# A change to a kernel

A Trainium2 kernel in raw Bass for eight cores. Each change is traced through the code before it is run; then its result is given, and at the end why.

## The inputs

From the reference program:

~~~python
kernel_name = 'mk_macaron_d2_jaxref_r8_d034b1'
~~~

The reference program's inputs, by name, type and shape, before any split over the cores:

~~~text
L0_attn_x: float32 [8, 256, 128]
L0_attn_Wqkv: float32 [384, 128]
L0_attn_Wproj: float32 [128, 128]
L0_attn_bproj: float32 [128]
L0_ffn_norm_g: float32 [128]
L0_ffn_norm_b: float32 [128]
L0_ffn_slot_g: float32 [128]
L0_ffn_slot_b: float32 [128]
L0_ffn_scale: float32 [1]
L0_ffn_slot_embeds: float32 [16, 64, 128]
L0_ffn_Wg: float32 [16, 128, 256]
L0_ffn_bg: float32 [16, 256]
L0_ffn_Wu: float32 [16, 128, 256]
L0_ffn_bu: float32 [16, 256]
L0_ffn_Wd: float32 [16, 256, 128]
L0_ffn_bd: float32 [16, 128]
L1_attn_Wq: float32 [128, 128]
L1_attn_Wk: float32 [128, 128]
L1_attn_Wv: float32 [128, 128]
L1_attn_Wo: float32 [128, 128]
L1_attn_bo: float32 [128]
L1_attn_proj: float32 [16, 32, 8]
L1_ffn_w1_w: float32 [512, 128]
L1_ffn_w1_s: float32 [512]
L1_ffn_w2_w: float32 [512, 128]
L1_ffn_w2_s: float32 [512]
L1_ffn_h1_w: float32 [512, 512]
L1_ffn_h1_s: float32 [512]
L1_ffn_h2_w: float32 [512, 512]
L1_ffn_h2_s: float32 [512]
L1_ffn_w3_w: float32 [128, 512]
L1_ffn_w3_s: float32 [128]
~~~

## The kernel

This version passes the check below. Parts that the changes do not touch are left out, as marked.

~~~python
from contextlib import ExitStack
import concourse.bass as bass
import concourse.mybir as mybir
import numpy as np
ALU = mybir.AluOpType
ACT = mybir.ActivationFunctionType
F32 = mybir.dt.float32
F32R = mybir.dt.float32r
BF16 = mybir.dt.bfloat16
I32 = mybir.dt.int32
U16 = mybir.dt.uint16
AX_X = mybir.AxisListType.X
AX_XY = mybir.AxisListType.XY
P = 128
CORES, SEQ, D = 8, 256, 128
PER = SEQ // P
EXPERTS, SLOTS, FE = 16, 64, 256
NSLOT = EXPERTS * SLOTS
ST = NSLOT // P
BANKS_L = ST // 2
UP_BIAS, UP = 4 * FE, 6 * FE
DOWN_BIAS, DOWN = 4 * D, 5 * D
UP_LOADS = ((0, 4), (4, 6), (6, 8))
DOWN_LOADS = ((0, 4), (4, 8))
LOADS = (("up", 0), ("up", 1), ("up", 2), ("down", 0), ("down", 1))
HEADS, HD = 16, 8
FEAT = 32
HF = HEADS * FEAT
FG = HF // P
HG = HEADS // FG
QK_BANKS = ((0, 6), (1, 3))
NORM_BANK = (3, 0)
KEY_ORDER = (1, 0)
PHI_BANK = ((0, 1), (4, 5))
VA = HG * HD + HG
HID = 512
HK = HID // P
# ... lines 38 to 44 stand in the diff
MIXTURE_TILES = 13568
SLOT_BANK = ((2, 6), (3, 7))
DISP_BANK = (4, 5, 6, 4)
# ... lines 48 to 57 stand in the diff
LN_TOTALS = dict(moments=2 * PER, var=PER, rstd=PER, z=PER, zturned=PER)
# ... lines 59 to 65 stand in the diff
TOTALS = {"m1": MOE_TOTALS, "f1": FFN_TOTALS}
EARLY = {}
LATE = {}
def columns(table, parts):
    at = 0
    for name, width in parts:
        table[name] = slice(at, at + width)
        at += width
    return at
# ... lines 75 to 79 left out
def build(nc, ins, out):
    with ExitStack() as ctx:
        def sb(name, shape, dtype=F32, scope=ctx):
            return scope.enter_context(nc.sbuf_tensor(name, shape, dtype))
        sems = {}
        def sem(name):
            stage, _, what = name.partition("_")
            if stage in ("m0", "m1", "f0", "f1") and what != "x":
                name = f"{stage[0]}_{what}"
            if name not in sems:
                sems[name] = ctx.enter_context(nc.semaphore(name))
            return sems[name]
# ... lines 92 to 94 left out
        def reached(name, value):
            return sem(name), value + earlier(name)
# ... lines 97 to 107 left out
        ident_r = sb("ident_r", [P, P], F32R)
# ... lines 109 to 111 left out
        z = {st: sb(f"z_{st}", [P, PER, D]) for st in STAGES}
        bn = {st: sb(f"bn_{st}", [P, PER, 6]) for st in STAGES}
        mom = {st: sb(f"mom_{st}", [P, PER, 2]) for st in STAGES}
        var = {st: sb(f"var_{st}", [P, PER]) for st in STAGES}
        rstd = {st: sb(f"rstd_{st}", [P, PER]) for st in STAGES}
        x_bias = sb("x_bias", [P, 2, PER, D])
        w3_half = sb("w3_half", [P, D])
        den_rows = sb("den_rows", [1, P + D + HEADS])
        qk_feat = sb("qk_feat", [P, 2, HF])
# ... lines 121 to 127 stand in the diff
        slot_col = sb("slot_col", [P, 2])
        slot_stat = sb("slot_stat", [P, ST, 8])
        slot_r = sb("slot_r", [P, 2, ST])
        moe = ExitStack()
# ... lines 132 to 138 stand in the diff
        negmax_s = sb("negmax_s", [P, ST], F32, moe)
        zsum_s = sb("zsum_s", [P, ST], F32, moe)
        rz_s = sb("rz_s", [P, ST], F32, moe)
# ... lines 142 to 150 stand in the diff
        la = ExitStack()
        la_zt = sb("la_zt", [P, SEQ], F32, la)
        la_v = sb("la_v", [P, PER, D + 2], F32, la)
        la_exp = sb("la_exp", [P, 2, SEQ], F32, la)
        la_min = sb("la_min", [P, 2, SEQ], F32, la)
        la_feat = sb("la_feat", [P, 2, SEQ], F32, la)
        la_kv = sb("la_kv", [P, D + HEADS], F32, la)
        la_den = sb("la_den", [P, PER, HEADS], F32, la)
# ... lines 159 to 176 left out
        sb("mixture_tiles", [P, MIXTURE_TILES], F32, beyond)
        experts = ExitStack()
        w_up = sb("w_up", [P, ST, UP], F32, experts)
        w_down = sb("w_down", [P, ST, DOWN], F32, experts)
# ... lines 181 to 187 left out
        act_lo = sb("act_lo", [P, 2, HK, SEQ], F32R, ffn)
        ffn.close()
        beyond.close()
        ps = ctx.enter_context(nc.psum_tensor("ps", [P, 8, 512], F32))
        block = ctx.enter_context(nc.Block())
        def half(i):
            return slice(i * P, i * P + P)
        def lt(name):
            return late[:, LATE[name]]
        def early_col(name):
            return early[:, EARLY[name]]
        slot_rows = disp[:].rearrange("p k i n -> p (k i n)")[:, 0:NSLOT].rearrange("p (t d) -> p t d", t=ST)
        SH = ST // 2
        def rows_of(h, engine):
            return [h * SH + j for j in range(SH) if ROWS_BY[h][j] == engine]
        @block.sync
        def _(sp):
            for h in range(2):
                sp.dma_start(slot_rows[:, h * SH:h * SH + SH, :].rearrange("p t d -> p (t d)"), ins["slot_embeds"][h])\
                    .then_inc(sem(f"ld_slots{h}"), 16)
            sp.dma_start(norm_rows[:], ins["norm_rows"]).then_inc(sem("ld_rows"), 16)
            for part, n in LOADS:
                dst, (a, b) = (w_up, UP_LOADS[n]) if part == "up" else (w_down, DOWN_LOADS[n])
# ... lines 211 to 218 left out
        def _(pool):
# ... lines 220 to 223 left out
            def affine_rows(st):
                gain, bias = (norm_rows[:, k * D:k * D + D].unsqueeze(1).broadcast_to([P, PER, D]) for k in range(2))
                if st == "m0":
# ... lines 227 to 229 left out
                pool.tensor_tensor(z_gained[:], z[st][:], gain, ALU.mult).then_inc(sem(f"{st}_affine"), 1)
                pool.wait_ge(*reached(f"{st}_affine", 1))
                pool.tensor_tensor(z_full[:], z_gained[:], bias, ALU.add).then_inc(sem(f"{st}_z_full"), 1)
            def with_bias(st, k, name):
# ... lines 234 to 236 left out
                pool.tensor_tensor(x_bias[:, k], x[:], lt(name).unsqueeze(1).broadcast_to([P, PER, D]), ALU.add)\
# ... lines 238 to 243 left out
            def slot_deviation(h):
                pool.wait_ge(sem("slot_var"), h + 1)
                cut = slice(h * SH, h * SH + SH)
                pool.tensor_tensor(slot_r[:, 1, cut], slot_r[:, 0, cut], half_power[:, 0:SH], ALU.pow).then_inc(sem("slot_rstd"), 1)
            def slot_norms(h):
                pool.wait_ge(sem("slot_shift"), h + 1)
                for t in rows_of(h, "P"):
                    pool.tensor_scalar(slot_rows[:, t, :], slot_rows[:, t, :], slot_r[:, 1, t:t + 1], slot_stat[:, t, 0:1], ALU.mult, ALU.add)\
# ... lines 252 to 254 left out
            pool.tensor_tensor(rstd["m0"][:], var["m0"][:], half_power[:, 0:PER], ALU.pow).then_inc(sem("m0_rstd"), PER)
            slot_norms(0)
            slot_deviation(1)
            affine_rows("m0")
            pool.wait_ge(sem("ld_late"), 16)
            pool.dma_start(ffw_hi[:], ins["ffw"][:, 0:H2]).then_inc(sem("ffw_hi"), 16)
# ... lines 261 to 263 left out
            reciprocal_deviation("m1")
            affine_rows("m1")
# ... lines 266 to 270 left out
            rows = fa_phi[:, 0, :].rearrange("p (h m) -> p h m", m=FEAT)
            pool.tensor_tensor(rows, rows, fa_shift[:, 0, :].unsqueeze(2).broadcast_to([P, HEADS, FEAT]), ALU.subtract).then_inc(sem("fa_subP"), 1)
            reciprocal_deviation("f1")
        @block.tensor
        def _(pe):
            def turn(dst, src):
                return pe.transpose(dst, src, ident)
            def keep_clock(bank, n):
                for _ in range(n):
                    pe.matmul(ps[:, bank, :], zeros[:, 0:P], zeros[:], start=True, stop=True, skip_group_check=True)
            def turn_tokens(st, banks):
                for i in range(PER):
                    pe.wait_ge(*reached(f"{st}_z", i + 1))
                    turn(ps[:, banks[i], 0:P], z[st][:, i, :])\
                        .then_inc(sem(f"{st}_zturned"), 1)
            def turn_slot_rows(h):
                for j in range(SH):
                    who = ROWS_BY[h][j]
                    pe.wait_ge(sem(f"slot_norm{who}{h}"), ROWS_BY[h][:j + 1].count(who))
                    mm = turn(ps[:, SLOT_BANK[h][j // 2], half(j % 2)], slot_rows[:, h * SH + j, :])
                    if j % 2:
                        mm.then_inc(sem("slot_turned"), 1)
            def moe_tensor(st):
                if st == "m0":
# ... lines 295 to 299 left out
                    keep_clock(0, WARM["rows"])
# ... lines 301 to 308 left out
                for k in range(BANKS_L):
                    if st == "m0":
# ... lines 311 to 314 left out
                    if st == "m1" and k == 3:
                        pe.wait_ge(sem("qk_feat"), 2)
                    for h in range(2):
                        t = 2 * k + h
                        mm = pe.matmul(ps[:, k, h * SEQ:h * SEQ + SEQ], slot_t[:, half(t)], zt[:],
                                       start=h == 0, stop=False, skip_group_check=True)
                    mm.then_inc(sem(f"{st}_logits"), 1)
                def dispatch_ready(k):
                    pe.wait_ge(*reached(f"{st}_disp_b" if k < 2 else f"{st}_disp_a", k % 2 + 1))
                def turn_dispatch(k):
# ... lines 325 to 327 left out
                    for i in range(PER):
                        for h in range(2):
                            mm = turn(ps[:, DISP_BANK[k], i * SEQ + h * P:i * SEQ + h * P + P], disp_t[:, 2 * k + h, half(i)])
                    mm.then_inc(sem(f"{st}_disp_turned"), 1)
                def slots(k):
# ... lines 333 to 335 left out
                    if k >= 2:
                        pe.wait_ge(*reached(f"{st}_slots_t", k - 1))
                    for i in range(PER):
                        mm = pe.matmul(ps[:, SUM_BANK[k], 0:2 * P], z_full[:, i, :], disp[:, k, i, :], start=i == 0, stop=i == PER - 1)
                    mm.then_inc(sem(f"{st}_slots"), 1)
                turn_dispatch(0)
                turn_dispatch(1)
                turn_dispatch(2)
                slots(0)
                turn_dispatch(3)
                slots(1)
                slots(2)
                pe.wait_ge(*reached(f"{st}_max_part", PER))
                for i in range(PER):
# ... lines 350 to 391 stand in the diff
                    for f in range(2):
# ... lines 393 to 440 stand in the diff
                pe.wait_ge(sem("ld_late"), 16)
                wqkv = lt("wqkv")
                for i in range(PER):
                    pe.wait_ge(sem(f"{st}_zt"), i + 1)
                    pe.matmul(ps[:, 2 + i, 0:D], la_zt[:, half(i)], wqkv[:, D:2 * D], start=True, stop=True).then_inc(sem(f"{st}_keys"), 1)
                pe.matmul(ps[:, 1, 0:SEQ], wqkv[:, 0:D], la_zt[:], start=True, stop=True).then_inc(sem(f"{st}_queries"), 1)
                for i in range(PER):
                    mm = pe.matmul(ps[:, 7, half(i)], la_zt[:, half(i)], wqkv[:, 2 * D:3 * D], start=True, stop=True)
                mm.then_inc(sem(f"{st}_values"), 1)
                pe.wait_ge(sem("den_rows"), 3)
                for i in range(PER):
                    pe.matmul(ps[:, 4 + i, 0:D + HEADS], den_rows[:, 0:P], den_rows[:, P:], start=True, stop=False, skip_group_check=True)
                pe.wait_ge(sem(f"{st}_v"), 1)
                pe.wait_ge(sem("la_ones"), 1)
                for i in range(PER):
                    pe.wait_ge(sem(f"{st}_kfeat"), i + 1)
                    mm = pe.matmul(ps[:, 6, 0:D + 1], la_feat[:, 0, half(i)], la_v[:, i, 0:D + 1], start=i == 0, stop=i == PER - 1)
                mm.then_inc(sem(f"{st}_kv_sums"), 1)
# ... lines 459 to 461 left out
                for i in range(PER):
                    pe.matmul(ps[:, 4 + i, 0:D + HEADS], la_feat[:, 1, half(i)], la_kv[:], start=False, stop=True, skip_group_check=True)\
                        .then_inc(sem(f"{st}_sums"), 1)
                keep_clock(0, WARM["la_sums"])
                for i in range(PER):
                    pe.wait_ge(sem(f"{st}_o"), i + 1)
                    turn(ps[:, 2 + i, 0:P], la_o[:, i, :]).then_inc(sem(f"{st}_oturned"), 1)
                for i in range(PER):
                    pe.wait_ge(sem(f"{st}_ot"), i + 1)
                    pe.matmul(ps[:, 7 * i, 0:D], la_ot[:, half(i)], lt("wproj"), start=True, stop=True).then_inc(sem(f"{st}_projected"), 1)
                for k, bank in QK_BANKS:
                    pe.matmul(ps[:, bank, :], lt("wqk_rows")[:, k * D:k * D + D], lt("proj_bd"), start=True, stop=True).then_inc(sem("qk_feat_ps"), 1)
                keep_clock(1, WARM[st])
            def ffn_tensor(st):
                def network(exact):
# ... lines 477 to 480 left out
                    for o in range(HK):
                        for bank, block in ((o, o), (4 + o, HK + o)):
                            pe.matmul(ps[:, bank, 0:SEQ], w[:, half(block)], view(fz_hi[:]), start=True, stop=False, skip_group_check=True)
                        pe.wait_ge(*reached(f"{st}_zlo", PER))
                        for bank, block, name in ((o, o, "gate"), (4 + o, HK + o, "up")):
                            pe.matmul(ps[:, bank, 0:SEQ], w[:, half(block)], view(fz_lo[:]), start=False, stop=True, skip_group_check=True)\
                                .then_inc(sem(f"{st}_{name}"), 1)
                    for layer in range(2):
                        def product(k, part, o):
                            at = (W12, H1)[layer] + k * HID + o * P
                            return pe.matmul(ps[:, 4 * layer + o, 0:SEQ], w[:, at:at + P], view(part[:, layer, k, :]),
                                             start=k == 0 and part is act_hi, stop=k == HK - 1 and part is act_lo, skip_group_check=True)
# ... lines 493 to 514 left out
                for k in range(HK):
                    pe.wait_ge(*reached(f"{st}_whole2", k + 1))
                    for i in range(PER):
                        mm = pe.matmul(ps[:, i, 0:D], act_whole[:, 2, k, half(i)], ffw[:, H2 + k * D:H2 + k * D + D], start=k == 0, stop=k == HK - 1)
                        if k == HK - 1:
                            mm.then_inc(sem(f"{st}_last"), 1)
                if st != "f1":
                    keep_clock(2, WARM[st])
            def favor_tensor(st):
# ... lines 524 to 526 left out
                def features(a):
                    pe.matmul(ps[:, 4 + a, :], fa_zt[:, half(a % 2)], qk_feat[:, a // 2, :], start=True, stop=True).then_inc(sem(f"{st}_xw"), 1)
                def norms(k):
                    pe.wait_ge(sem(f"{st}_sq"), k + 1)
                    for i in range(PER):
                        for r in range(2):
                            at = i * P + r * 64
                            mm = pe.matmul(ps[r * 64:r * 64 + 64, NORM_BANK[k], i * HEADS:i * HEADS + HEADS], fa_sq[:, k, at:at + 64],
                                           lt("headcols"), start=True, stop=True)
                    mm.then_inc(sem(f"{st}_norms"), 1)
# ... lines 537 to 545 left out
                for i in range(PER):
                    mm = pe.matmul(ps[:, 1, half(i)], fa_zt[:, half(i)], fw[:, 2 * D:3 * D], start=True, stop=True)
                mm.then_inc(sem(f"{st}_vrows"), 1)
# ... lines 549 to 555 left out
                for n, i in enumerate(KEY_ORDER):
                    pe.wait_ge(sem(f"{st}_exp"), n + 1)
                    for g in range(FG):
                        for r in range(2):
                            at = g * P + r * 64
                            mm = pe.matmul(ps[r * 64:r * 64 + 64, 2, g * VA:g * VA + VA], fa_phi[:, i, at:at + 64],
                                           fa_v[:, i, g, :], start=False, stop=n == PER - 1, skip_group_check=True)
                mm.then_inc(sem(f"{st}_kv_sums"), 1)
                for i in range(PER):
                    pe.wait_ge(sem(f"{st}_exp"), PER + i + 1)
                    for g in range(FG):
                        mm = turn(ps[:, PHI_BANK[i][g // 2], half(g % 2)], fa_phi[:, PER + i, half(g)])
                        if g % 2:
                            mm.then_inc(sem(f"{st}_phi_turned"), 1)
                pe.wait_ge(sem(f"{st}_kv"), 1)
                for i in range(PER):
                    for side in range(2):
                        pe.wait_ge(sem(f"{st}_phit{side}"), i + 1)
                    for g in range(FG):
                        for r in range(2):
                            mm = pe.matmul(ps[r * 64:r * 64 + 64, 6 + i, g * VA:g * VA + VA], fa_phit[:, i, g, r * 64:r * 64 + 64], fa_kv[:, g, :],
                                           start=True, stop=True)
                    mm.then_inc(sem(f"{st}_sums"), 1)
                keep_clock(3, WARM["fa_sums"])
                for i in range(PER):
                    pe.wait_ge(sem(f"{st}_o"), i + 1)
                    turn(ps[:, i, 0:P], fa_o[:, i, :]).then_inc(sem(f"{st}_oturned"), 1)
                for i in range(PER):
                    pe.wait_ge(sem(f"{st}_ot"), i + 1)
                    pe.matmul(ps[:, 4 + i, 0:D], fa_ot[:, half(i)], fw[:, 3 * D:4 * D], start=True, stop=True).then_inc(sem(f"{st}_projected"), 1)
# ... lines 586 to 589 left out
        def _(act):
            ffw_low = ffw[:, 0:H2].bitcast(U16).rearrange("p (c h) -> p c h", h=2)[:, :, 0]
            def low_halves(u):
                if u > 0:
                    act.wait_ge(sem("inexact_sum"), u)
                act.activation(differs[:], ffw_low[:, u * LOW:u * LOW + LOW], ACT.Copy, accum_out=inexact_sum[:, u:u + 1])\
                    .then_inc(sem("inexact_sum"), 1)
            def moe_scalar(st):
                def exponentials(k):
                    act.wait_ge(*reached(f"{st}_max_s", k + 1))
                    for h in range(2):
                        t = 2 * k + h
                        act.activation(disp_t[:, t, :], ps[:, k, h * SEQ:h * SEQ + SEQ], ACT.Exp, bias=negmax_s[:, t:t + 1],
                                       accum_out=zsum_s[:, t:t + 1]).then_inc(sem(f"{st}_exp"), 1)
                def dispatch(k):
                    act.wait_ge(*reached(f"{st}_disp_turned", k + 1))
                    act.copy(disp[:, k].rearrange("p i n -> p (i n)"), ps[:, DISP_BANK[k], :]).then_inc(sem(f"{st}_disp_a"), 1)
                def slots_out(k):
                    act.wait_ge(*reached(f"{st}_slots", k + 1))
                    act.copy(slots_t[:, 2 * k * P:2 * k * P + 2 * P], ps[:, SUM_BANK[k], 0:2 * P]).then_inc(sem(f"{st}_slots_t"), 1)
                def combine_weights(k):
                    act.wait_ge(*reached(f"{st}_shifted", k + 1))
                    act.activation(comb[:, 2 * k:2 * k + 2, :].rearrange("p t n -> p (t n)"), ps[:, k, :], ACT.Exp).then_inc(sem(f"{st}_comb"), 1)
                if st == "m0":
# ... lines 614 to 616 left out
                    act.copy(ident_r[:], ident).then_inc(sem("ident_r"), 1)
# ... lines 618 to 626 left out
                def tokens_out(i):
                    act.wait_ge(*reached(f"{st}_zturned", i + 1))
                    act.activation(zt[:, half(i)], ps[:, 4 + i, 0:P], ACT.Identity, bias=early_col("norm_b"), scale=early_col("norm_g"))\
                        .then_inc(sem(f"{st}_zt{i}"), 1)
                if st == "m0":
# ... lines 632 to 639 left out
                for k in range(BANKS_L):
                    exponentials(k)
                dispatch(2)
                slots_out(0)
                dispatch(3)
                slots_out(1)
                slots_out(2)
                slots_out(3)
                for k in range(BANKS_L):
# ... lines 649 to 675 stand in the diff
                    act.preload_act_table(ACT.Exp)
            def linear_attention_scalar(st):
                for i in range(PER):
                    act.wait_ge(sem(f"{st}_zturned"), i + 1)
                    act.copy(la_zt[:, half(i)], ps[:, 7 * i, 0:P]).then_inc(sem(f"{st}_zt"), 1)
                for i in range(PER):
                    act.wait_ge(sem(f"{st}_keys"), i + 1)
                    act.activation(la_exp[:, 0, half(i)], ps[:, 2 + i, 0:D], ACT.Exp).then_inc(sem(f"{st}_kexp"), 1)
# ... lines 684 to 686 left out
                act.copy(la_v[:, :, 0:D], ps[:, 7, 0:SEQ].rearrange("p (i c) -> p i c", i=PER)).then_inc(sem(f"{st}_v"), 1)
                for i in range(PER):
                    act.wait_ge(sem(f"{st}_oturned"), i + 1)
                    act.copy(la_ot[:, half(i)], ps[:, 2 + i, 0:P]).then_inc(sem(f"{st}_ot"), 1)
                act.wait_ge(sem("ld_ffw"), 16)
                for u in range(CHECKS_LA):
                    low_halves(u)
                for k, bank in QK_BANKS:
                    act.wait_ge(sem("qk_feat_ps"), k + 1)
                    act.mul(qk_feat[:, k, :], ps[:, bank, :], QK_SCALE).then_inc(sem("qk_feat"), 1)
            def ffn_scalar(st):
                for i in range(PER):
                    act.wait_ge(*reached(f"{st}_zturned", i + 1))
                    act.copy(fz_hi[:, half(i)], ps[:, 6 + i, 0:P]).then_inc(sem(f"{st}_zhi"), 1)
# ... lines 701 to 704 left out
                def rounded(o):
                    act.wait_ge(*reached(f"{st}_mixed", o + 1))
                    act.copy(act_hi[:, 0, o, :], act_whole[:, 0, o, :]).then_inc(sem(f"{st}_hi0"), 1)
# ... lines 708 to 713 left out
                act.preload_act_table(ACT.Gelu)
                for layer in range(2):
                    for o in range(HK):
                        act.wait_ge(*reached(f"{st}_hidden{layer}", o + 1))
                        scale = scales[:, (2 + layer) * HK + o:(2 + layer) * HK + o + 1]
                        if layer == 0:
                            act.activation(act_hi[:, 1, o, :], ps[:, o, 0:SEQ], ACT.Gelu, scale=scale).then_inc(sem(f"{st}_hi1"), 1)
                        act.activation(act_whole[:, layer + 1, o, :], ps[:, 4 * layer + o, 0:SEQ], ACT.Gelu, scale=scale)\
# ... lines 722 to 724 left out
            def favor_scalar(st):
                for i in range(PER):
                    act.wait_ge(sem(f"{st}_zturned"), i + 1)
                    act.copy(fa_zt[:, half(i)], ps[:, 6 + i, 0:P]).then_inc(sem(f"{st}_zt"), 1)
# ... lines 729 to 733 left out
                act.copy(fa_phi[:, 0, :], ps[:, 4, :]).then_inc(sem(f"{st}_copied"), 1)
                squares(1)
                def exponentials(tiles):
                    for a in tiles:
# ... lines 738 to 742 left out
                for i in range(PER):
                    act.mul(fa_v[:, i, :, 0:HG * HD], ps[:, 1, half(i)].rearrange("p (g d) -> p g d", g=FG), rstd[st][:, i:i + 1])\
# ... lines 745 to 752 left out
                for i in range(PER):
                    act.wait_ge(sem(f"{st}_oturned"), i + 1)
                    act.copy(fa_ot[:, half(i)], ps[:, i, 0:P]).then_inc(sem(f"{st}_ot"), 1)
# ... lines 756 to 760 left out
        def _(dve):
            def normalise(st):
                go = Steps(f"{st}_moments")
                a, b = (1.0 + LN_EPS, LN_EPS * LN_EPS) if st[0] == "m" else (1.0, LN_EPS)
                for i in range(PER):
# ... lines 766 to 772 left out
                    dve.tensor_scalar(var[st][:, i:i + 1], mom[st][:, i, 1:2], a, b, ALU.mult, ALU.add).then_inc(sem(f"{st}_var"), 1)
            def scaled(st):
                for i in range(PER):
                    dve.wait_ge(*reached(f"{st}_rstd", i + 1))
                    dve.tensor_scalar(z[st][:, i, :], x[:, i, :], mom[st][:, i, 0:1], rstd[st][:, i:i + 1], ALU.subtract, ALU.mult)\
                        .then_inc(sem(f"{st}_z"), 1)
            def first_moments():
                go = Steps("m0_moments")
                dve.wait_ge(sem("ld_first"), 16)
                for i in range(PER):
                    dve.bn_stats(bn["m0"][:, i, :], x[:, i, :]).then_inc(*go.step())
                for i in range(PER):
                    dve.wait_ge(go.sem, i + 1)
                    dve.bn_aggr(mom["m0"][:, i, :], bn["m0"][:, i, :]).then_inc(*go.step())
                dve.wait_ge(go.sem, go.n)
                dve.tensor_scalar(var["m0"][:], mom["m0"][:, :, 1], 1.0 + LN_EPS, LN_EPS * LN_EPS, ALU.mult, ALU.add).then_inc(sem("m0_var"), PER)
# ... lines 789 to 792 left out
            def slot_moments(h):
# ... lines 794 to 797 left out
                cut = slice(h * SH, h * SH + SH)
                dve.tensor_scalar(slot_r[:, 0, cut], slot_stat[:, cut, 1], LN_EPS, None, ALU.add).then_inc(sem("slot_var"), 1)
            def slots_turned_out(h):
                dve.wait_ge(sem("slot_turned"), 2 * h + 2)
                dve.wait_ge(sem("slot_col"), 2)
                dve.tensor_scalar(slot_t[:, h * 512 + 2 * P:h * 512 + 512], ps[:, SLOT_BANK[h][1], 0:2 * P], slot_col[:, 0:1], slot_col[:, 1:2],
                                  ALU.mult, ALU.add).then_inc(sem("slot_tV"), 1)
            def token_out(st, i):
                dve.wait_ge(*reached(f"{st}_zturned", i + 1))
                dve.tensor_scalar(zt[:, half(i)], ps[:, 4 + i, 0:P], early_col("norm_g"), early_col("norm_b"), ALU.mult, ALU.add)\
                    .then_inc(sem(f"{st}_zt{i}"), 1)
            def logit_maximum(st, k):
                dve.wait_ge(*reached(f"{st}_logits", k + 1))
                dve.tensor_reduce(negmax_s[:, 2 * k:2 * k + 2], ps[:, k, :].rearrange("p (t n) -> p t n", t=2), AX_X, ALU.max, negate=True)\
                    .then_inc(sem(f"{st}_max_s"), 1)
            def slot_norms(h):
                dve.wait_ge(sem("slot_shift"), h + 1)
                for t in rows_of(h, "V"):
                    dve.tensor_scalar(slot_rows[:, t, :], slot_rows[:, t, :], slot_r[:, 1, t:t + 1], slot_stat[:, t, 0:1], ALU.mult, ALU.add)\
                        .then_inc(sem(f"slot_normV{h}"), 1)
            def slot_shift(h):
                dve.wait_ge(sem("slot_rstd"), h + 1)
                cut = slice(h * SH, h * SH + SH)
                dve.scalar_tensor_tensor(slot_stat[:, cut, 0], slot_stat[:, cut, 0], -1.0, slot_r[:, 1, cut], ALU.mult, ALU.mult)\
                    .then_inc(sem("slot_shift"), 1)
            def slot_columns():
                dve.wait_ge(sem("ld_first"), 16)
                for k, name in enumerate(("slot_g", "slot_b")):
                    dve.tensor_tensor(slot_col[:, k:k + 1], early_col(name), early_col("scale"), ALU.mult).then_inc(sem("slot_col"), 1)
            def moe_vector(st):
                if st == "m0":
# ... lines 829 to 843 left out
                    for k in range(1, BANKS_L):
                        logit_maximum(st, k)
                    dve.memset(eout[:, :, D:D + 2], 2.0).then_inc(sem("twos"), 1)
                else:
# ... lines 848 to 850 left out
                    for k in range(BANKS_L):
                        logit_maximum(st, k)
                for k in range(2):
                    dve.wait_ge(*reached(f"{st}_disp_turned", k + 1))
                    dve.tensor_copy(disp[:, k].rearrange("p i n -> p (i n)"), ps[:, DISP_BANK[k], :]).then_inc(sem(f"{st}_disp_b"), 1)
                dve.wait_ge(*reached(f"{st}_exp", ST))
                for i in range(PER):
                    dve.tensor_reduce(max_part[:, half(i)], ps[:, 0:BANKS_L, :].rearrange("p k (h i n) -> p i n k h", h=2, i=PER)[:, i],
                                      AX_XY, ALU.max).then_inc(sem(f"{st}_max_part"), 1)
                dve.reciprocal(rz_s[:], zsum_s[:]).then_inc(sem(f"{st}_rz"), 1)
                dve.wait_ge(*reached(f"{st}_max_turned", 1))
                dve.tensor_reduce(negmax_n[:], ps[:, 6, 0:SEQ].rearrange("p (i s) -> p i s", i=PER), AX_X, ALU.max, negate=True)\
                    .then_inc(sem(f"{st}_negmax_n"), 1)
                def biased(t):
# ... lines 865 to 903 stand in the diff
                    dve.tensor_reduce(inexact_max[0:1, 1:2], ps[0:1, 4, 0:P], AX_X, ALU.max).then_inc(sem("inexact_max"), 1)
                    dve.wait_ge(sem("inexact_max"), 2)
                    dve.tensor_scalar(inexact[:], inexact_max[0:1, 1:2], 0.0, None, ALU.not_equal).then_inc(sem("inexact"), 1)
                for i in range(PER):
                    dve.wait_ge(*reached(f"{st}_combined", i + 1))
                    dve.reciprocal(zcol[:, i:i + 1], ps[:, 6 + i, D:D + 1]).then_inc(sem(f"{st}_zcol"), 1)
                    dve.wait_ge(*reached(f"{st}_zcol", i + 1))
                    dve.scalar_tensor_tensor(x[:, i, :], ps[:, 6 + i, 0:D], zcol[:, i:i + 1], x[:, i, :], ALU.mult, ALU.add).then_inc(sem(f"{st}_x"), 1)
            def linear_attention_vector(st):
                def key_features(i):
                    dve.wait_ge(sem(f"{st}_kexp"), i + 1)
                    dve.tensor_scalar(la_min[:, 0, half(i)], la_exp[:, 0, half(i)], 1.0, None, ALU.min).then_inc(sem(f"{st}_kmin"), 1)
                    dve.wait_ge(sem(f"{st}_kmin"), i + 1)
                    dve.scalar_tensor_tensor(la_feat[:, 0, half(i)], ps[:, 2 + i, 0:D], 0.0, la_min[:, 0, half(i)], ALU.max, ALU.add)\
# ... lines 918 to 926 left out
                dve.scalar_tensor_tensor(la_feat[:, 1, :], ps[:, 1, 0:SEQ], 0.0, la_min[:, 1, :], ALU.max, ALU.add).then_inc(sem(f"{st}_qfeat"), 1)
                dve.wait_ge(sem("ld_late"), 16)
                dve.wait_ge(sem(f"{st}_kv_sums"), 1)
                dve.tensor_scalar(la_kv[:, D:D + HEADS], lt("headcols"), ps[:, 6, D:D + 1], None, ALU.mult).then_inc(sem(f"{st}_kv"), 1)
                dve.tensor_tensor(la_kv[:, 0:D], ps[:, 6, 0:D], lt("headmask"), ALU.mult).then_inc(sem(f"{st}_kv"), 1)
# ... lines 932 to 934 left out
                for i in range(PER):
                    dve.wait_ge(sem(f"{st}_divide"), i + 1)
                    dve.tensor_tensor(la_o[:, i, :].rearrange("p (h d) -> p h d", d=HD), ps[:, 4 + i, 0:D].rearrange("p (h d) -> p h d", d=HD),
                                      la_den[:, i, :].unsqueeze(2).broadcast_to([P, HEADS, HD]), ALU.mult).then_inc(sem(f"{st}_o"), 1)
                dve.wait_ge(sem(f"{st}_xbias"), 1)
                for i in range(PER):
                    dve.wait_ge(sem(f"{st}_projected"), i + 1)
                    dve.tensor_tensor(x[:, i, :], ps[:, 7 * i, 0:D], x_bias[:, 0, i, :], ALU.add).then_inc(sem(f"{st}_x"), 1)
            def ffn_vector(st):
# ... lines 944 to 950 left out
                for i in range(PER):
                    dve.wait_ge(*reached(f"{st}_zhi", i + 1))
                    dve.tensor_tensor(fz_lo[:, half(i)], ps[:, 6 + i, 0:P], as32(fz_hi[:, half(i)]), ALU.subtract).then_inc(sem(f"{st}_zlo"), 1)
                scales = lt("ffn_s")
                for o in range(HK):
                    dve.wait_ge(*reached(f"{st}_up", o + 1))
                    dve.wait_ge(*reached(f"{st}_silu", o + 1))
                    dve.scalar_tensor_tensor(act_whole[:, 0, o, :], ps[:, 4 + o, 0:SEQ], scales[:, HK + o:HK + o + 1], silu_out[:, o, :],
                                             ALU.mult, ALU.mult).then_inc(sem(f"{st}_mixed"), 1)
# ... lines 960 to 962 left out
                if st == "f0":
                    w3 = ffw[:, H2:].rearrange("p (k d) -> p k d", k=HK)
                    dve.tensor_scalar(w3_half[:], lt("w3_s"), 0.5, None, ALU.mult).then_inc(sem("w3_half"), 1)
                    dve.wait_ge(sem("w3_half"), 1)
                    dve.wait_ge(sem("ld_ffw"), 16)
                    dve.tensor_tensor(w3, w3, w3_half[:].unsqueeze(1).broadcast_to([P, HK, D]), ALU.mult).then_inc(sem("w3_scaled"), 1)
                for o in range(HK):
                    low(1, o, "whole1")
                for i in range(PER):
                    dve.wait_ge(*reached(f"{st}_last", i + 1))
                    dve.tensor_tensor(x[:, i, :], ps[:, i, 0:D], x[:, i, :], ALU.add).then_inc(sem(f"{st}_x"), 1)
            def favor_vector(st):
                def by_head(ap):
                    return ap.rearrange("p (h m) -> p h m", m=FEAT)
                def maximum(a):
                    dve.wait_ge(sem(f"{st}_xw"), a + 1)
                    dve.tensor_reduce(fa_max[:, a, :], by_head(ps[:, 4 + a, :]), AX_X, ALU.max).then_inc(sem(f"{st}_max"), 1)
                def shift(a):
                    i = a % PER
                    dve.wait_ge(sem(f"{st}_max"), a + 1)
                    dve.wait_ge(sem(f"{st}_norms"), a // PER + 1)
                    dve.wait_ge(sem(f"{st}_rstd"), i + 1)
                    dve.scalar_tensor_tensor(fa_shift[:, a, :], ps[:, NORM_BANK[a // PER], i * HEADS:i * HEADS + HEADS], rstd[st][:, i:i + 1],
                                             fa_max[:, a, :], ALU.mult, ALU.add).then_inc(sem(f"{st}_shift"), 1)
                def subtract(a):
                    dve.wait_ge(sem(f"{st}_shift"), a + 1)
                    dve.tensor_tensor(by_head(fa_phi[:, a, :]), by_head(ps[:, 4 + a, :]),
                                      fa_shift[:, a, :].unsqueeze(2).broadcast_to([P, HEADS, FEAT]), ALU.subtract).then_inc(sem(f"{st}_sub"), 1)
# ... lines 991 to 995 left out
                shift(0)
# ... lines 997 to 1002 left out
                dve.tensor_tensor(fa_kv[:], ps[:, 2, 0:FG * VA].rearrange("p (g v) -> p g v", g=FG), lt("featmask").unsqueeze(1).broadcast_to([P, FG, VA]),
                                  ALU.mult).then_inc(sem(f"{st}_kv"), 1)
# ... lines 1005 to 1011 left out
                for i in range(PER):
                    dve.wait_ge(sem(f"{st}_sums"), i + 1)
                    dve.tensor_scalar(den[i], sums[i][:, :, HG * HD:], ATT_EPS * FEAT, None, ALU.add).then_inc(*go.step())
# ... lines 1015 to 1017 left out
                    dve.tensor_tensor(fa_o[:, i, :].rearrange("p (g h d) -> p g h d", g=FG, h=HG),
                                      sums[i][:, :, 0:HG * HD].rearrange("p g (h d) -> p g h d", h=HG),
                                      den[i].unsqueeze(3).broadcast_to([P, FG, HG, HD]), ALU.mult).then_inc(sem(f"{st}_o"), 1)
                dve.wait_ge(sem(f"{st}_xbias"), 1)
                for i in range(PER):
                    dve.wait_ge(sem(f"{st}_projected"), i + 1)
                    dve.tensor_tensor(x[:, i, :], ps[:, 4 + i, 0:D], x_bias[:, 1, i, :], ALU.add).then_inc(sem(f"{st}_x"), 1)
            for st in STAGES:
                {"m": moe_vector, "l": linear_attention_vector, "f": ffn_vector}[st[0]](st) if st != "fa" else favor_vector(st)
def arrange(a):
# ... lines 1028 to 1031 left out
    rows = lambda m, k: np.ascontiguousarray(m.reshape(k, P, -1).transpose(1, 0, 2).reshape(P, -1))
# ... lines 1033 to 1058 left out
    down = np.concatenate([by_pair(a["L0_ffn_Wd"].reshape(EXPERTS, 2, P, D).transpose(0, 2, 1, 3)), by_slot(a["L0_ffn_bd"])], 2)
# ... lines 1060 to 1077 left out
~~~

## The check

Each version is built for the chip and then run in the instruction-level simulator with its race detector on. The run must end, and the outputs must be finite and agree with the reference within bounds. A version can fail by a data race, a semaphore race, a deadlock, NaN or inf, wrong values, a read of memory that it has not written, or a refusal by the build. The simulator fills memory that was never written with NaN and refuses most reads of bytes that still belong to an earlier tile.

## Change 1, to the kernel above

~~~diff
--- before.py
+++ after.py
@@ -38,7 +38,7 @@
 W12, H1 = 2 * HID, 2 * HID + HK * HID
 H2 = H1 + HK * HID
 FFW = H2 + HK * D
-LOW = H2 // ST
+LOW = H2 // 4
 LN_EPS = 1e-5
 ATT_EPS = 1e-6
 QK_SCALE = HD ** -0.5
@@ -48,10 +48,9 @@
 SUM_BANK = (7, 5, 7, 5)
 ROWS_BY = ("PPAA", "VVAA")
 TOKENS = PER * D
-CHECKS_LA = 2
-CHECKS_M1 = (0, 1, 2, 3, 4, 5)
-CHECKED = 6
-LEAD = 4
+CHECKS = 4
+CHECKS_LA = 1
+HALF_T = ST // 2
 WARM = {"start": 14, "tokens": 6, "rows": 4, "slots": 2, "m0": 10, "la_kv": 2, "la_sums": 3, "la": 0, "m1": 10, "f0": 4, "fa_sums": 3, "fa": 8}
 STAGES = ("m0", "la", "m1", "f0", "fa", "f1")
 BEFORE = dict(zip(STAGES, ("ld",) + STAGES[:-1]))
@@ -59,7 +58,7 @@
 MOE_TOTALS = dict(
     LN_TOTALS, zt0=1, zt1=1, affine=1, z_full=1, logits=BANKS_L, max_s=BANKS_L, exp=ST, rz=1, disp_turned=BANKS_L,
     disp_a=BANKS_L // 2, disp_b=BANKS_L // 2, slots=BANKS_L, slots_t=BANKS_L, max_part=PER, max_turned=1, negmax_n=1, shifted=BANKS_L,
-    comb=BANKS_L, gate_up=ST, biased=ST, gelu=ST, hmid=ST, hturned=ST, hmid_t=ST, down=ST, eout=ST, combined=PER, zcol=PER)
+    comb=BANKS_L, gate_up=ST, biased=ST, gelu=ST // 2, hmid=ST // 2, hturned=ST, hmid_t=ST, down=ST // 2, eout=ST // 2, combined=PER, zcol=PER)
 FFN_TOTALS = dict(
     LN_TOTALS, zhi=PER, zlo=PER, gate=HK, up=HK, silu=HK, mixed=HK, hidden0=HK, hidden1=HK, whole1=HK, whole2=HK, last=PER,
     **{f"{part}{layer}": HK for part in ("hi", "lo") for layer in range(2)})
@@ -121,7 +120,7 @@
         ffw = sb("ffw", [P, FFW])
         ffw_hi = sb("ffw_hi", [P, H2], F32R)
         differs = sb("differs", [P, LOW])
-        inexact_sum = sb("inexact_sum", [P, ST])
+        inexact_sum = sb("inexact_sum", [P, CHECKS])
         inexact_max = sb("inexact_max", [P, 2])
         inexact = sb("inexact", [1, 1], I32)
         slot_t = sb("slot_t", [P, NSLOT])
@@ -132,7 +131,7 @@
         zt = sb("zt", [P, SEQ], F32, moe)
         z_full = sb("z_full", [P, PER, D], F32, moe)
         z_gained = sb("z_gained", [P, PER, D], F32, moe)
-        gate_up = sb("gate_up", [P, LEAD, 2 * FE], F32, moe)
+        gate_up = sb("gate_up", [P, ST, 2 * FE], F32, moe)
         disp_t = sb("disp_t", [P, ST, SEQ], F32, moe)
         disp = sb("disp", [P, BANKS_L, PER, 2 * P], F32, moe)
         comb = sb("comb", [P, ST, SEQ], F32, moe)
@@ -142,9 +141,9 @@
         max_part = sb("max_part", [P, SEQ], F32, moe)
         negmax_n = sb("negmax_n", [P, PER], F32R, moe)
         slots_t = sb("slots_t", [P, NSLOT], F32, moe)
-        gate = sb("gate", [P, 2, FE], F32, moe)
-        hmid = sb("hmid", [P, 2, FE], F32, moe)
-        hmid_t = sb("hmid_t", [P, LEAD, FE], F32, moe)
+        gate = sb("gate", [P, HALF_T, FE], F32, moe)
+        hmid = sb("hmid", [P, ST, FE], F32, moe)
+        hmid_t = sb("hmid_t", [P, ST, FE], F32, moe)
         eout = sb("eout", [P, ST, D + 2], F32, moe)
         zcol = sb("zcol", [P, PER], F32, moe)
         moe.close()
@@ -350,42 +349,45 @@
                     mm = turn(ps[:, 6, half(i)], max_part[:, half(i)])
                 mm.then_inc(sem(f"{st}_max_turned"), 1)
                 slots(3)
-                pe.wait_ge(*reached(f"{st}_negmax_n", 1))
-                if st == "m0":
-                    pe.wait_ge(sem("ident_r"), 1)
-                for k in range(BANKS_L):
-                    for i in range(PER):
-                        mm = pe.matmul(ps[:, k, :].rearrange("p (h i n) -> p i h n", h=2, i=PER)[:, i],
-                                       negmax_n[:, i:i + 1].broadcast_to([P, P]),
-                                       ident_r[:].unsqueeze(1).broadcast_to([P, 2, P]),
-                                       start=False, stop=i == PER - 1, skip_group_check=True)
-                    mm.then_inc(sem(f"{st}_shifted"), 1)
+                def shift():
+                    pe.wait_ge(*reached(f"{st}_negmax_n", 1))
+                    if st == "m0":
+                        pe.wait_ge(sem("ident_r"), 1)
+                    for k in range(BANKS_L):
+                        for i in range(PER):
+                            mm = pe.matmul(ps[:, k, :].rearrange("p (h i n) -> p i h n", h=2, i=PER)[:, i],
+                                           negmax_n[:, i:i + 1].broadcast_to([P, P]),
+                                           ident_r[:].unsqueeze(1).broadcast_to([P, 2, P]),
+                                           start=False, stop=i == PER - 1, skip_group_check=True)
+                        mm.then_inc(sem(f"{st}_shifted"), 1)
                 def gate_and_up(t):
                     pe.wait_ge(*reached(f"{st}_slots_t", BANKS_L if t == 1 else t // 2 + 1))
-                    if t >= 2:
-                        pe.wait_ge(*reached(f"{st}_biased", t - 1))
+                    if t >= HALF_T:
+                        pe.wait_ge(*reached(f"{st}_biased", t - HALF_T + 1))
                     for n, (a, _) in enumerate(UP_LOADS):
                         if st == "m0" and a == t:
                             pe.wait_ge(sem(f"ld_up{n}"), 16)
                     for e in range(2):
-                        mm = pe.matmul(ps[e * SLOTS:e * SLOTS + SLOTS, 4 + t % 2, :], slots_t[:, t * P + e * SLOTS:t * P + e * SLOTS + SLOTS],
+                        mm = pe.matmul(ps[e * SLOTS:e * SLOTS + SLOTS, 4 + t % HALF_T, :], slots_t[:, t * P + e * SLOTS:t * P + e * SLOTS + SLOTS],
                                        w_up[:, t, e * 2 * FE:e * 2 * FE + 2 * FE], start=True, stop=True)
                     mm.then_inc(sem(f"{st}_gate_up"), 1)
                 def turn_hidden(t):
-                    pe.wait_ge(*reached(f"{st}_hmid", t + 1))
-                    if t < 2:
+                    pe.wait_ge(*reached(f"{st}_hmid", t // 2 + 1))
+                    if t < HALF_T:
                         pe.wait_ge(*reached(f"{st}_comb", t + 1))
                     else:
-                        pe.wait_ge(*reached(f"{st}_hmid_t", t - 1))
+                        pe.wait_ge(*reached(f"{st}_hmid_t", t - HALF_T + 1))
                     for f in range(2):
-                        mm = turn(ps[:, t % 2, half(f)], hmid[:, t % 2, half(f)])
+                        mm = turn(ps[:, t % HALF_T, half(f)], hmid[:, t, half(f)])
                     mm.then_inc(sem(f"{st}_hturned"), 1)
                 def down(t):
                     pe.wait_ge(*reached(f"{st}_hmid_t", t + 1))
-                    if t < 2:
-                        pe.wait_ge(*reached(f"{st}_comb", t + 3))
-                    else:
-                        pe.wait_ge(*reached(f"{st}_eout", t - 1))
+                    bank = 4 + t // 2 % 2
+                    if t % 2 == 0:
+                        if t < HALF_T:
+                            pe.wait_ge(*reached(f"{st}_biased", HALF_T + t // 2 + 1))
+                        else:
+                            pe.wait_ge(*reached(f"{st}_eout", t // 2 - 1))
                     for n, (a, _) in enumerate(DOWN_LOADS):
                         if st == "m0" and a == t:
                             pe.wait_ge(sem(f"ld_down{n}"), 16)
@@ -393,48 +395,39 @@
                         for e in range(2):
                             rows = slice(e * SLOTS, e * SLOTS + SLOTS)
                             at = e * 2 * D + f * D
-                            mm = pe.matmul(ps[rows, 2 + t % 2, 0:D], hmid_t[:, t % LEAD, f * P + e * SLOTS:f * P + e * SLOTS + SLOTS],
+                            mm = pe.matmul(ps[rows, bank, half(t % 2)], hmid_t[:, t, f * P + e * SLOTS:f * P + e * SLOTS + SLOTS],
                                            w_down[:, t, at:at + D], start=f == 0, stop=f == 1, skip_group_check=True)
-                    mm.then_inc(sem(f"{st}_down"), 1)
-                def combine(t, tiles=range(PER)):
-                    pe.wait_ge(*reached(f"{st}_eout", t + 1))
-                    if t == 0:
-                        pe.wait_ge(*reached(f"{st}_comb", BANKS_L))
-                        pe.wait_ge(*reached(f"{st}_slots_t", BANKS_L))
-                        if st == "m0":
-                            pe.wait_ge(sem("twos"), 1)
-                    for i in tiles:
-                        mm = pe.matmul(ps[:, 6 + i, 0:D + 1], comb[:, t, half(i)], eout[:, t, 0:D + 1], start=t == 0, stop=t == ST - 1)
-                        if t == ST - 1:
-                            mm.then_inc(sem(f"{st}_combined"), 1)
-                for t in range(LEAD):
+                    if t % 2:
+                        mm.then_inc(sem(f"{st}_down"), 1)
+                def combine(t, i):
+                    pe.wait_ge(*reached(f"{st}_eout", t // 2 + 1))
+                    mm = pe.matmul(ps[:, 6 + i, 0:D + 1], comb[:, t, half(i)], eout[:, t, 0:D + 1], start=t == 0, stop=t == ST - 1)
+                    if t == ST - 1:
+                        mm.then_inc(sem(f"{st}_combined"), 1)
+                gate_and_up(0)
+                shift()
+                for t in range(1, ST):
                     gate_and_up(t)
-                for u in range(0, ST, 2):
-                    pair = (u, u + 1)
-                    for t in pair:
-                        turn_hidden(t)
-                    for t in pair:
-                        if t + LEAD < ST:
-                            gate_and_up(t + LEAD)
-                    for t in pair:
-                        if t >= 2:
-                            down(t - 2)
-                    for t in pair:
-                        if t >= LEAD:
-                            combine(t - LEAD)
-                if st == "m1":
-                    pe.wait_ge(*reached("m1_biased", ST))
-                    pe.wait_ge(sem("inexact_max"), 1)
-                    turn(ps[0:1, 4, 0:P], inexact_max[:, 0:1]).then_inc(sem("inexact_turned"), 1)
-                down(ST - 2)
-                down(ST - 1)
-                combine(ST - 4)
-                combine(ST - 3, (0,))
-                combine(ST - 2, (0,))
-                combine(ST - 1, (0,))
-                combine(ST - 3, (1,))
-                combine(ST - 2, (1,))
-                combine(ST - 1, (1,))
+                for t in range(HALF_T):
+                    turn_hidden(t)
+                for t in range(HALF_T):
+                    down(t)
+                for t in range(HALF_T, ST):
+                    turn_hidden(t)
+                if st == "m0":
+                    pe.wait_ge(sem("twos"), 1)
+                for t in range(HALF_T):
+                    for i in range(PER):
+                        combine(t, i)
+                for t in range(HALF_T, ST):
+                    down(t)
+                for pair in ((4, 5), (6, 7)):
+                    for i in range(PER):
+                        for t in pair:
+                            combine(t, i)
+                    if st == "m1" and pair[0] == 4:
+                        pe.wait_ge(sem("inexact_max"), 1)
+                        turn(ps[0:1, 4, 0:P], inexact_max[:, 0:1]).then_inc(sem("inexact_turned"), 1)
                 keep_clock(2, WARM[st])
             def linear_attention_tensor(st):
                 turn_tokens(st, (0, 7))
@@ -649,27 +642,27 @@
                     combine_weights(k)
                 act.preload_act_table(ACT.Gelu)
                 def gelu(t):
-                    act.wait_ge(*reached(f"{st}_biased", t + 1))
-                    if t >= 2:
-                        act.wait_ge(*reached(f"{st}_hmid", t - 1))
-                    act.activation(gate[:, t % 2, :], gate_up[:, t % LEAD, 0:FE], ACT.Gelu).then_inc(sem(f"{st}_gelu"), 1)
+                    act.wait_ge(*reached(f"{st}_biased", t + 2))
+                    if t >= HALF_T:
+                        act.wait_ge(*reached(f"{st}_hmid", (t - HALF_T) // 2 + 1))
+                    at = t % HALF_T
+                    act.activation(gate[:, at:at + 2, :], gate_up[:, t:t + 2, 0:FE], ACT.Gelu).then_inc(sem(f"{st}_gelu"), 1)
                 def hidden_out(t):
                     act.wait_ge(*reached(f"{st}_hturned", t + 1))
-                    if t >= LEAD:
-                        act.wait_ge(*reached(f"{st}_down", t - LEAD + 1))
-                    act.copy(hmid_t[:, t % LEAD, :], ps[:, t % 2, 0:FE]).then_inc(sem(f"{st}_hmid_t"), 1)
+                    act.copy(hmid_t[:, t, :], ps[:, t % HALF_T, 0:FE]).then_inc(sem(f"{st}_hmid_t"), 1)
                 gelu(0)
-                gelu(1)
-                for u in range(0, ST, 2):
-                    pair = (u, u + 1)
-                    for t in pair:
-                        hidden_out(t)
-                    for t in pair:
-                        if t + 2 < ST:
-                            gelu(t + 2)
-                    for t in pair:
-                        if st == "m1" and t in CHECKS_M1:
-                            low_halves(CHECKS_LA + CHECKS_M1.index(t))
+                gelu(2)
+                if st == "m1":
+                    low_halves(CHECKS_LA)
+                gelu(4)
+                for t in range(HALF_T):
+                    hidden_out(t)
+                gelu(6)
+                for t in range(HALF_T, ST):
+                    hidden_out(t)
+                if st == "m1":
+                    for u in range(CHECKS_LA + 1, CHECKS):
+                        low_halves(u)
                 if st == "m1":
                     act.preload_act_table(ACT.Silu)
                 else:
@@ -865,39 +858,30 @@
                     if t == 0:
                         dve.wait_ge(*reached(f"{st}_rz", 1))
                     dve.wait_ge(*reached(f"{st}_gate_up", t + 1))
-                    if t >= LEAD:
-                        dve.wait_ge(*reached(f"{st}_hmid", t - LEAD + 1))
-                    dve.scalar_tensor_tensor(gate_up[:, t % LEAD, :], ps[:, 4 + t % 2, :], rz_s[:, t:t + 1], w_up[:, t, UP_BIAS:], ALU.mult, ALU.add)\
+                    dve.scalar_tensor_tensor(gate_up[:, t, :], ps[:, 4 + t % HALF_T, :], rz_s[:, t:t + 1], w_up[:, t, UP_BIAS:], ALU.mult, ALU.add)\
                         .then_inc(sem(f"{st}_biased"), 1)
                 def mix(t):
-                    dve.wait_ge(*reached(f"{st}_gelu", t + 1))
-                    if t >= 2:
-                        dve.wait_ge(*reached(f"{st}_hturned", t - 1))
-                    dve.tensor_tensor(hmid[:, t % 2, :], gate_up[:, t % LEAD, FE:2 * FE], gate[:, t % 2, :], ALU.mult).then_inc(sem(f"{st}_hmid"), 1)
+                    dve.wait_ge(*reached(f"{st}_gelu", t // 2 + 1))
+                    at = t % HALF_T
+                    dve.tensor_tensor(hmid[:, t:t + 2, :], gate_up[:, t:t + 2, FE:2 * FE], gate[:, at:at + 2, :], ALU.mult).then_inc(sem(f"{st}_hmid"), 1)
                 def experts_out(t):
-                    dve.wait_ge(*reached(f"{st}_down", t + 1))
-                    dve.tensor_tensor(eout[:, t, 0:D], ps[:, 2 + t % 2, 0:D], w_down[:, t, DOWN_BIAS:], ALU.add).then_inc(sem(f"{st}_eout"), 1)
-                for t in (0, 1):
+                    dve.wait_ge(*reached(f"{st}_down", t // 2 + 1))
+                    dve.tensor_tensor(eout[:, t:t + 2, 0:D], ps[:, 4 + t // 2 % 2, 0:2 * D].rearrange("p (t d) -> p t d", t=2),
+                                      w_down[:, t:t + 2, DOWN_BIAS:], ALU.add).then_inc(sem(f"{st}_eout"), 1)
+                for t in range(HALF_T):
                     biased(t)
-                for t in (0, 1):
+                for t in (0, 2):
                     mix(t)
-                for t in (2, 3):
-                    biased(t)
-                for u in range(0, ST, 2):
-                    pair = (u, u + 1)
-                    for t in pair:
-                        if t + 2 < ST:
-                            mix(t + 2)
-                    for t in pair:
-                        if t + LEAD < ST:
-                            biased(t + LEAD)
-                    for t in pair:
-                        if t >= 2:
-                            experts_out(t - 2)
-                    if st == "m1" and u == CHECKED - 2:
-                        dve.wait_ge(sem("inexact_sum"), ST)
-                        dve.tensor_reduce(inexact_max[:, 0:1], inexact_sum[:], AX_X, ALU.max).then_inc(sem("inexact_max"), 1)
-                for t in (ST - 2, ST - 1):
+                    biased(t + 4)
+                    biased(t + 5)
+                for t in (4, 6):
+                    mix(t)
+                for t in (0, 2):
+                    experts_out(t)
+                if st == "m1":
+                    dve.wait_ge(sem("inexact_sum"), CHECKS)
+                    dve.tensor_reduce(inexact_max[:, 0:1], inexact_sum[:], AX_X, ALU.max).then_inc(sem("inexact_max"), 1)
+                for t in (4, 6):
                     experts_out(t)
                 if st == "m1":
                     dve.wait_ge(sem("inexact_turned"), 1)
~~~

### Trace

1. The hunks, in order.
 - `LOW = H2 // 4`: slice width of `differs` and of the ffw low halves.
 - `CHECKS = 4`, `CHECKS_LA = 1` and `HALF_T` replace the LEAD constants.
 - `MOE_TOTALS`: gelu, hmid, down and eout become 4.
 - `inexact_sum` becomes [P, 4].
 - `gate_up`, `hmid` and `hmid_t` grow to ST slots and `gate` to 4.
 - PE: `gate_and_up` uses banks 4-7, `turn_hidden` banks 0-3, `down` halves of banks 4 and 5, `combine` banks 6 and 7, in a new order.
 - ACT: paired gelu and new places for `low_halves`.
 - DVE: paired `mix` and `experts_out`.

2. Check counts. H2 = 1024 + 2048 + 2048 = 5120, so LOW = 1280 and 4 slices cover 5120. The la stage runs u = 0; m1 runs `low_halves(CHECKS_LA)` = 1, then 2 and 3. That gives 4 increments, and DVE waits `sem("inexact_sum"), CHECKS` = 4. All four columns are written. The counts agree.

3. Totals. `gelu` runs at 0, 2, 4, 6: 4. `mix` the same: 4. `down` increments on odd t: 4. `experts_out` runs at 0, 2, 4, 6: 4. `hturned`, `hmid_t`, `biased` and `gate_up` stay 8. The offsets taken by `reached` match.

4. Are banks 4-7 free for `gate_and_up`? At t=0, bank 4 was last copied by `dispatch(3)`, whose result `slots(3)` consumes; the wait inside `slots` lies in left-out lines. At t=1 the wait is slots_t 4, which frees banks 5 and 7. Bank 6 was last read by the negmax_n reduce, and `shift()` waits negmax_n before t=2. At t=4 biased 1 frees bank 4; at t=7 biased 4 frees bank 7. These close.

5. `turn_hidden`. t=0 waits hmid 1 and comb 1, so bank 0's logits have been read. t=3 waits hmid 2 and comb 4. t=4 waits hmid_t 1, the copy out of bank 0. t=7 waits hmid_t 4. Closed.

6. `down`. t=0 waits biased 5: bank 4 held tile 4. t=2 waits biased 6: bank 5 held tile 5. t=4 waits eout 1 and t=6 waits eout 2, freeing banks 4 and 5 again. Does the start of t=1 damage t=0 in the same bank? The Trainium skill's PSUM page says `first_mm` clears bits and not data, and t=0's group of two is finished by then. Closed.

7. `combine` overwrites banks 6 and 7, where tiles 6 and 7 of gate_up lay. `turn_hidden(6)` waits hmid 4, which needs gelu 4, which waits biased 8. PE passes that before `combine(0, 0)`. The comb 4 wait was met at `turn_hidden(3)`. The inexact transpose into bank 4 follows the eout 3 wait. Closed.

8. Cycle check. gelu(4) needs biased 6 and hmid 1; DVE gives `mix(0)`, biased 4 and 5 before asking for gelu 2, and ACT issued gelu(2) earlier. gelu(6) needs biased 8 and hmid 2, both issued before `mix(4)` blocks on gelu 3. PE's down(4) needs eout 1, issued after mix(6), which needs only gelu(6). In m1 the inexact_sum wait needs ACT past `hidden_out(7)`, which PE serves before down(4). No cycle.

9. Space inside the moe scope, floats per partition, in allocation order. zt, z_full, z_gained: 768. gate_up 8 × 512 = 4096, to 4864. disp_t, disp, comb: 6144, to 11008. negmax_s, zsum_s, rz_s: 24, to 11032. max_part to 11288, negmax_n to 11290, slots_t to 12314, gate (1024) to 13338, hmid (2048) to 15386, hmid_t (2048) to 17434, eout (1040) to 18474, zcol to 18476. The old sum is 18476 − 2048 − 512 − 1536 − 1024 = 13356.

10. What depends on that sum? `MIXTURE_TILES = 13568` is unchanged. The line `sb("mixture_tiles", [P, MIXTURE_TILES], F32, beyond)` reserves a placeholder, and w_up and w_down follow it in `experts`. moe was closed before, so its bytes are handed out again; the placeholder is what keeps the weights above the moe tiles. 13356 plus small padding fits below 13568, which accounts for the number. The new 18476 passes it by 4908 floats, about 19 KiB. Where `beyond` opens is in left-out lines; the name and the old fit indicate that it starts at moe's base.

11. Which bytes meet? w_up starts near 13568 with 1536 floats per tile: tile 0 to 15104, tile 1 to 16640, tile 2 to 18176, tile 3 from there. So most of hmid lies on tiles 0 and 1, hmid_t on tiles 1 and 2, eout on tiles 2 and 3.

12. Who orders those accesses? In m0, `dve.memset(eout[:, :, D:D + 2], 2.0)` runs after the logit maxima. The load of w_up's tiles 0-3 is issued by sync, and its completion semaphore ld_up0 is waited for in the printed code only by PE, in `gate_and_up(0)`. The memset follows the logits and precedes the DVE's wait on gate_up, so no printed wait orders it with that DMA. A DMA write and a DVE write touch the same bytes of w_up tiles 2 and 3. If the memset comes first, the twos become weights; if last, the weights become 2.0.

13. Later consequence. Even if the load lands first, m0's `mix`, `hidden_out` and `experts_out` write hmid, hmid_t and eout over w_up tiles 0-3, and no printed line loads them again. On a chip, m1's `gate_and_up` would then multiply m0's leftovers: finite, wrong.

14. `differs` grows by 640 floats; the total of the persistent tiles cannot be formed from the printed lines. The experts' addresses do not move through moe's growth, so no refusal for space follows from it.

15. Weighing. The semaphore and bank rework closes. The enlarged moe tiles outgrow an unchanged placeholder and land on the resident expert weights. The unordered memset against the weight DMA is met first, ahead of m1's reads of the overwritten weights, so a data race is the forecast. The remaining doubt is the left-out base of `beyond`.

Verdict before the run: it fails with a data race (chance of passing: 9 in 100).

### Result

The version failed with a data race.

~~~text
RaceCondition: Single-core race (core 0)
WRITE(eout) without proper synchronization with prior op WRITE(w_up) that updates ld_up0 to 16, but this WRITE only waited on ld_up0 >= 0. The prior op is SDMA packets on HWDGE queue of SP (qSPDynamicHW) engines 0,1,2,3,4,5,6,7,8,9,10,11,12,13,14,15 (#3 on engine 0).
Prior Instruction I-55 :  SP DMACopy out=[dt.float32@w_up_set:[[12288, 128], [1, 6144]]] in=[dt.float32@in_w_up0_set:[[6144, 128], [1, 6144]]] queue=qSPDynamicHW mode=Copy oob_is_err=True cce_op=AluOpType.bypass single_packet=False ant_dge_precooked=True  update:S[ld_up0]+=16
Current Instruction I-1613 : DVE Memset out=[dt.float32@eout_set+128:[[1040, 128], [130, 8], [1, 2]]] mode=Const constant=1073741824  update:S[twos]++1
~~~

## Trying a fix

Steps 9 to 12 found it: moe needs 18476 floats against `MIXTURE_TILES = 13568`, so `eout` meets `w_up` under `ld_up0`. Enlarging the placeholder risks the space limit; in-place `gate`/`hmid` save 3072 and the dead `disp_t`, serving as `hmid_t`, saves 2048, leaving 13356.

~~~diff
--- before.py
+++ after.py
@@ -142,7 +142,5 @@
         negmax_n = sb("negmax_n", [P, PER], F32R, moe)
         slots_t = sb("slots_t", [P, NSLOT], F32, moe)
-        gate = sb("gate", [P, HALF_T, FE], F32, moe)
-        hmid = sb("hmid", [P, ST, FE], F32, moe)
-        hmid_t = sb("hmid_t", [P, ST, FE], F32, moe)
+        hmid_t = disp_t
         eout = sb("eout", [P, ST, D + 2], F32, moe)
         zcol = sb("zcol", [P, PER], F32, moe)
@@ -379,5 +377,5 @@
                         pe.wait_ge(*reached(f"{st}_hmid_t", t - HALF_T + 1))
                     for f in range(2):
-                        mm = turn(ps[:, t % HALF_T, half(f)], hmid[:, t, half(f)])
+                        mm = turn(ps[:, t % HALF_T, half(f)], gate_up[:, t, half(f)])
                     mm.then_inc(sem(f"{st}_hturned"), 1)
                 def down(t):
@@ -646,6 +644,5 @@
                     if t >= HALF_T:
                         act.wait_ge(*reached(f"{st}_hmid", (t - HALF_T) // 2 + 1))
-                    at = t % HALF_T
-                    act.activation(gate[:, at:at + 2, :], gate_up[:, t:t + 2, 0:FE], ACT.Gelu).then_inc(sem(f"{st}_gelu"), 1)
+                    act.activation(gate_up[:, t:t + 2, 0:FE], gate_up[:, t:t + 2, 0:FE], ACT.Gelu).then_inc(sem(f"{st}_gelu"), 1)
                 def hidden_out(t):
                     act.wait_ge(*reached(f"{st}_hturned", t + 1))
@@ -863,6 +860,5 @@
                 def mix(t):
                     dve.wait_ge(*reached(f"{st}_gelu", t // 2 + 1))
-                    at = t % HALF_T
-                    dve.tensor_tensor(hmid[:, t:t + 2, :], gate_up[:, t:t + 2, FE:2 * FE], gate[:, at:at + 2, :], ALU.mult).then_inc(sem(f"{st}_hmid"), 1)
+                    dve.tensor_tensor(gate_up[:, t:t + 2, 0:FE], gate_up[:, t:t + 2, FE:2 * FE], gate_up[:, t:t + 2, 0:FE], ALU.mult).then_inc(sem(f"{st}_hmid"), 1)
                 def experts_out(t):
                     dve.wait_ge(*reached(f"{st}_down", t // 2 + 1))
~~~

All moe tiles end at 13356, below the weights. The waits on `biased`, `gelu` and `hmid` order the in-place chain. `hidden_out` follows `hturned`, hence every `turn_dispatch`; m1's exponentials follow m1 logits, hence m0's `down`. Counts and banks stay. The risk is left-out code that uses `disp_t` later, or early writes to la or fa tiles that now meet shifted moe tiles. Chance of passing: 82 in 100.

The patched version passed the check.

The pass confirms that tiles ending at 13356 leave the weights alone; the patched version was not run on a chip. The patch cures the fault and keeps the eight slots, the banks and the pairing. It gives up `gate`, `hmid` and `hmid_t` as separate tiles. `gelu`'s wait for `hmid` at `t >= HALF_T` now guards no buffer. The space risk of a larger placeholder is a guess at left-out tiles. `MIXTURE_TILES` remains a hand-written number to derive.

## Why change 1 failed

Memory that a closed scope hands out again is protected by the placeholder's size, or, where the contents are no longer needed, by ordering between its old and new users, for a DMA such as the `w_up` load for example by a wait on its semaphore. The rule comes from `moe.close()` and `sb("mixture_tiles", ...)`. Before the change `eout` ended below 13568, so its memset needed no wait on the weight load.

A chip would be harmed. The Trainium skill's architecture overview calls unsynced access to the same memory a real hazard, and m0's `hmid`, `hmid_t` and `eout` writes would destroy `w_up` weights that no printed line reloads before m1 (not run).

The trace in hindsight. The forecast was right. Steps 9 to 12 decided it.

Step 10 inferred the base of `beyond` from left-out lines; the reported overlap confirms that the weights lie within the moe range. Step 4 left a wait inside `slots` to left-out lines; the patched version passes with the same banks and order, so nothing in the run speaks against it. The overwritten weights of step 13 (not run) cannot arise in the patched version, whose moe tiles end at 13356, before the placeholder's end at 13568.

To carry over. When tiles in a scope that is closed and reused grow, re-add the scope in elements and compare it with any hand-written placeholder constant that keeps later buffers above it. Then check which early DMA loads write the overlapped bytes.
